# A change to a kernel

A Trainium2 kernel in raw Bass. Each change is traced through the code before it is run; then its result is given, and at the end why.

## The inputs

The reference program's inputs, by name, type and shape:

~~~text
L0_attn_a_x: float32 [4, 1024, 128]
L0_attn_a_Wk: float32 [128, 128]
L0_attn_a_Wq: float32 [128, 128]
L0_attn_a_Wv: float32 [128, 128]
L0_attn_a_Wo: float32 [128, 128]
L0_attn_a_bo: float32 [128]
L0_attn_a_kln_w: float32 [8]
L0_attn_a_kln_b: float32 [8]
L0_attn_a_qln_w: float32 [8]
L0_attn_a_qln_b: float32 [8]
L0_attn_b_ternary_factor_u: float32 [1024, 128]
L0_attn_b_ternary_factor_v: float32 [1024, 128]
L0_ffn_ln1_g: float32 [128]
L0_ffn_ln1_b: float32 [128]
L0_ffn_attn_w: float32 [128, 128]
L0_ffn_ln2_g: float32 [128]
L0_ffn_ln2_b: float32 [128]
L0_ffn_gate_w: float32 [8, 128]
L0_ffn_gate_proj: float32 [8, 512, 128]
L0_ffn_up_proj: float32 [8, 512, 128]
L0_ffn_down_proj: float32 [8, 128, 512]
~~~

## The kernel

This version passes the check below. Parts that the changes do not touch are left out, as marked.

~~~python
from contextlib import ExitStack
import concourse.bass as bass
from concourse import mybir
F32 = mybir.dt.float32
F32R = mybir.dt.float32r
BF16 = mybir.dt.bfloat16
U32 = mybir.dt.uint32
I32 = mybir.dt.int32
ALU = mybir.AluOpType
ACT = mybir.ActivationFunctionType
AX = mybir.AxisListType
P = 128
BATCH, SEQ, DIM = 4, 1024, 128
TILES = SEQ // P
ALL = BATCH * TILES
HALF = 512
EPS = 1e-5
HEADS, HD = 16, 8
GROUP = 4
GROUPS = HEADS // GROUP
STACK = P // GROUP
MASKED = -1e30
CH, RANK = 16, 64
# ... lines 24 to 28 left out
TOP = 2
# ... lines 30 to 35 left out
ROW = DIM + 2
DUMP = TOP * ALL * P
# ... lines 38 to 46 left out
    def __init__(self, eng, sem, base=0):
        self.eng, self.sem, self.base, self.n = eng, sem, base, 0
# ... lines 49 to 73 left out
    both = k["x_dev"][:, plain.start:twice.stop]
# ... lines 75 to 77 left out
    both = slice(plain.start, twice.stop)
# ... lines 79 to 95 left out
def setup_phase(nc, d, k):
    with ExitStack() as ctx, ExitStack() as phase:
# ... lines 98 to 100 left out
        def sem(name):
            sems.append(ctx.enter_context(nc.semaphore(name)))
            return sems[-1]
# ... lines 104 to 146 left out
        def _(act):
# ... lines 148 to 154 left out
            act.copy(plain_w[:, 0:DIM], small_turned[:, 0:DIM])
            act.wait_ge(row_zero, 1)
            act.copy(constant_row[:, P - 1:P], k["ln_cols"][:, 1:2]).then_inc(row_done, 1)
            act.wait_ge(gates_full, 1)
            act.copy(gained_w[:, DIM + EXPERTS:], gate_ps[:, 0:EXPERTS])
            act.copy(k["gate_bias"][:, :], gate_ps[:, EXPERTS:2 * EXPERTS]).then_inc(gates_done, 1)
            act.wait_ge(folded_full, 1)
            act.copy(plain_w[:, DIM:DIM + EXPERTS], gate_ps[:, 2 * EXPERTS:3 * EXPERTS]).then_inc(folded_done, 1)
# ... lines 163 to 165 left out
            act.copy(k["head_w"][:, :], weight_ps[:, 0:HEAD_COLS]).then_inc(copied, 1)
        @block.gpsimd
        def _(pool):
# ... lines 169 to 176 left out
            pool.memset(k["ones"][:, :], 1.0).then_inc(below_ones, 1)
# ... lines 178 to 183 left out
            pool.tensor_scalar(centring[:, :], k["ones"][:, :], -1.0 / DIM, None, ALU.mult).then_inc(centring_part, 1)
# ... lines 185 to 195 left out
        def _(dve):
# ... lines 197 to 199 left out
            dve.memset(k["v1"][:, :, :, HD + 1:STACK], 0.0)
# ... lines 201 to 222 left out
        def _(pe):
# ... lines 224 to 232 left out
            pe.matmul(row_numbers[:, 0:1], k["below"][:, :], k["ones"][:, 0:1], start=True, stop=True)
            pe.matmul(row_numbers[:, 1:1 + ALL], k["ones"][:, :], k["below"][:, 0:ALL],
# ... lines 235 to 238 left out
            pe.matmul(gate_ps[:, EXPERTS:2 * EXPERTS], k["ones"][:, :], gate_parts[:, 1, :], start=True, stop=True).then_inc(gates_full, 1)
# ... lines 240 to 248 left out
def attention_phase(nc, d, k):
    RINGS = 6
    HALVES_OF = 2
# ... lines 252 to 257 left out
    with ExitStack() as ctx, ExitStack() as phase:
# ... lines 259 to 261 left out
        def sem(name):
            sems.append(ctx.enter_context(nc.semaphore(name)))
            return sems[-1]
# ... lines 265 to 284 left out
        ones_column = k["ones"][:, 0:1]
# ... lines 286 to 327 left out
        MOVED = {4: HALF}
        def prob_cols(j, q0, q1):
            off = MOVED.get(j, 0)
# ... lines 331 to 419 left out
        def head_rows(h):
            return slice(h * STACK, (h + 1) * STACK)
# ... lines 422 to 426 left out
        def _(sp):
# ... lines 428 to 435 left out
            def spread(u, g, made):
                u.wait_emptied(sp, made)
                for h in range(GROUP):
                    rows = head_rows(h)
                    sp.dma_start(k_apart[g % 2][rows, h, :].bitcast(F32), kT[g % 2][rows, :].bitcast(F32)).then_inc(k_spread, 16)
# ... lines 441 to 468 left out
        def _(pe):
# ... lines 470 to 515 left out
            def weigh(u, b, g, j, made):
# ... lines 517 to 525 left out
                for q0, q1 in ((lo, max(lo, HALF)), (max(lo, HALF), SEQ)):
                    if q0 == q1:
                        continue
                    for h in range(GROUP):
                        mm = pe.matmul(o_acc[h * STACK:(h + 1) * STACK, q0:q1], v1[:, j, g * GROUP + h, :],
# ... lines 531 to 539 left out
            def project_out(u, n, turned):
                out = u.next()
                u.wait_empty(pe, turned)
# ... lines 543 to 545 left out
            def group(u, b, g, prev, prep, follows, shifted, high=None):
                G, nb = GROUPS * b + g, (b + 1 if g == GROUPS - 1 else b)
                ahead, last_of_prev = (g + 1) % GROUPS, u.n
                score_made, stacks, z_made, normed, turned, shifted_high = {}, [], [], [], [], high
                for what, n in sequence(g, prev, prep, follows):
# ... lines 551 to 573 left out
                    elif what == "turn_tokens":
                        turned.append(turn_tokens(u, n, normed[n]))
                    elif what == "project_out":
                        project_out(u, n, turned[n])
# ... lines 578 to 612 left out
            turned = [turn_tokens(u, n, normed[n]) for n in range(HALVES_OF)]
            for n in range(HALVES_OF):
                project_out(u, n, turned[n])
        @block.scalar
        def _(act):
# ... lines 618 to 626 left out
            def empty_z(u, tiles):
                src = u.next()
                u.wait_full(act)
                act.copy(zT[:, tiles[0] * P:(tiles[-1] + 1) * P], src[:, 0:len(tiles) * P]).then_inc(u.free(), 1)
            def projected(u, t):
                src = u.next()
                u.wait_full(act)
                act.copy(qk[:, t, :, :, :].rearrange("p a h s -> p (a h s)"), src[:, 0:2 * DIM])
                act.copy(v_next[:, t, :, :].rearrange("p h s -> p (h s)"), src[:, 2 * DIM:3 * DIM]).then_inc(u.free(), 1)
                return u.n
            def values(u, made):
                for n in made:
                    u.wait_emptied(act, n)
                act.copy(v1[:, :, :, 0:HD], v_next[:, :, :, :]).then_inc(v_ready, 1)
            def empty(u, dst):
                src = u.next()
                u.wait_full(act)
                act.copy(dst, src[:, :]).then_inc(u.free(), 1)
# ... lines 645 to 649 left out
            def empty_out(G):
                act.wait_ge(weighed, G + 1)
                act.copy(oT[:, :], o_acc[:, :]).then_inc(o_free, 1)
# ... lines 653 to 709 left out
        def _(pool):
# ... lines 711 to 713 left out
            def affine(nb, a, heads=slice(0, HEADS)):
                one = qk[:, :, a, heads, :]
                rows = [P, TILES, heads.stop - heads.start, HD]
                pool.wait_ge(rstd_ready, nb + 1)
                pool.tensor_tensor(one, one, qk_rstd[:, a, :, heads].unsqueeze(3).broadcast_to(rows), ALU.mult).then_inc(scaled_done, 1)
                for i in range(2):
                    w = k["ln_rows"][:, (2 * a + i) * HD:(2 * a + i + 1) * HD].unsqueeze(1).unsqueeze(1).broadcast_to(rows)
# ... lines 721 to 791 left out
        def _(dve):
# ... lines 793 to 818 left out
            def first_group(u, link):
                heads = slice(0, GROUP)
                rows = [P, TILES, GROUP, HD]
# ... lines 822 to 834 left out
                for a in range(2):
                    one = qk[:, :, a, heads, :]
                    ins = dve.tensor_tensor(one, one, qk_rstd[:, a, :, heads].unsqueeze(3).broadcast_to(rows), ALU.mult)
                link(ins)
                for i in range(2):
                    for a in range(2):
                        one = qk[:, :, a, heads, :]
                        w = k["ln_rows"][:, (2 * a + i) * HD:(2 * a + i + 1) * HD].unsqueeze(1).unsqueeze(1).broadcast_to(rows)
# ... lines 843 to 870 left out
            def normalise(u, link, g, n):
# ... lines 872 to 874 left out
                o = src[:, :].rearrange("p (t h s) -> p t h s", t=HALF_T, s=STACK)
# ... lines 876 to 970 left out
def moe_phase(nc, d, k, name, first_time, out_dram=None, first_half=0):
# ... lines 972 to 978 left out
    HALF_TILES = ALL // HALVES
# ... lines 980 to 988 left out
    with ExitStack() as ctx, ExitStack() as phase:
# ... lines 990 to 992 left out
        def sem(n):
            sems.append(ctx.enter_context(nc.semaphore(f"{name}_{n}")))
            return sems[-1]
# ... lines 996 to 1002 left out
        rows = [k["rows0"], sb("rows1", [P, HALF_TILES, ROW])]
# ... lines 1004 to 1032 left out
        flat_rows = [r[:, :, :].rearrange("p t e -> p (t e)") for r in rows]
# ... lines 1034 to 1093 left out
        def _(sp):
# ... lines 1095 to 1117 left out
            def bring_back(a):
# ... lines 1119 to 1121 left out
                rows = back_rows[0:DUMP, :].rearrange("(t p n) e -> p t n e", p=P, n=TOP)
                for g in range(HALF_GROUPS):
                    at = a * HALF_TILES + g * GTOK
                    sp.dma_start(landing(a, g).rearrange("p (t n e) -> p t n e", n=TOP, e=DIM),
                                 rows[:, at:at + GTOK, :, :]).then_inc(landed[a * HALF_GROUPS + g], 16)
            if first_time:
                sp.wait_ge(weight_full, CHUNKS)
                for rows, src in ((slice(0, RANK), "u"), (slice(RANK, P), "v")):
                    sp.dma_start(factors[rows], d[src].rearrange("(c r) z -> r c z", r=RANK)).then_inc(factors_in, 16)
# ... lines 1131 to 1150 left out
            def store(g):
                rows = out_dram.rearrange("b (n p) e -> p (b n) e", p=P)
                x = k["x"][:, :].rearrange("p (n e) -> p n e", e=DIM)
                sp.wait_ge(token_done, GTOK * (g + 1))
                sp.dma_start(rows[:, g * GTOK:(g + 1) * GTOK, :], x[:, g * GTOK:(g + 1) * GTOK, :]).then_inc(out_stored, 16)
# ... lines 1156 to 1164 left out
        def _(pe):
# ... lines 1166 to 1200 left out
            def count(a):
# ... lines 1202 to 1204 left out
                mm = pe.matmul(tally[a][:, FLAT:2 * FLAT], k["ones"][:, :], flat, start=True, stop=True)
                if not first_half:
                    mm = pe.matmul(tally[a][:, 2 * FLAT:2 * FLAT + P], k["ones"][:, :], k["below"][:, :], start=True, stop=True)
# ... lines 1208 to 1291 left out
        def _(act):
# ... lines 1293 to 1308 left out
            def keep_rows(a):
                act.wait_ge(second_scaled, a + 1 - first_half)
                for g in groups(a):
                    for t in range(GTOK):
                        at, mine = g * GTOK + t, g * GTOK + t - a * HALF_TILES
                        ins = act.activation(rows[a][:, mine, 0:DIM], h[:, at * DIM:(at + 1) * DIM], ACT.Identity,
                                             bias=away2[:, mine:mine + 1], scale=rstd2[:, mine:mine + 1])
                    ins.then_inc(norm_kept, 1)
            def weight_high(c):
                _, mat, cols = chunk(c)
                act.wait_ge(weight_full, c + 1)
                if mat == 2:
                    act.copy(w_down[:, cols], out[c % 2][:, :]).then_inc(down_taken, 1)
                else:
                    act.copy(w_hi[mat][:, cols], out[c % 2][:, :]).then_inc(weight_hi, 1)
# ... lines 1324 to 1355 left out
            if first_time:
                act.wait_ge(factors_in, 32)
                act.activation(k["uv"][:, :], k["uv"][:, :], ACT.Identity, scale=MSG_SCALE).then_inc(factors_scaled, 1)
                for i in range(FACTOR_PARTS):
                    act.wait_ge(factors_turned, i + 1)
                    act.copy(k["uvT"][:, i * HALF:(i + 1) * HALF], factor_bank[i][:, :]).then_inc(factors_kept, 1)
            act.wait_ge(gap_ready, 1)
            act.activation(ratio[:, :], second[:, :], ACT.Exp).then_inc(ratio_ready, 1)
            def high_rows(b):
# ... lines 1365 to 1367 left out
                act.copy(t_hi[b % 2][:, :], t32[b % 2][:, :]).then_inc(t_hi_ready, 1)
            def copy_turned(b):
# ... lines 1370 to 1373 left out
                act.copy(innerT[p][:, :], inner_turn[p][:, :]).then_inc(innerT_ready[p], 1)
# ... lines 1375 to 1390 left out
        def _(pool):
# ... lines 1392 to 1406 left out
            def send(a, j):
                t, n = j // TOP, j % TOP
                to = k["early_rows"][:, n, t:t + 1] if first_half and not a else row_of[:, n, a * HALF_TILES + t:a * HALF_TILES + t + 1]
                pool.indirect_dma_start(sent_rows[:, :], bass.IndirectOffsetOnAxis(ap=to, axis=0),
                                        rows[a][:, t, :], None).then_inc(sent[a], 16)
# ... lines 1412 to 1440 left out
        def _(dve):
# ... lines 1442 to 1517 left out
            def choose(a):
                mine = tiles(a)
                values, ours, others = logits[:, mine, :], pick[:, mine, :], other[:, mine, :]
                pick_first(ours, values, best[:, mine], rows[a][:, :, DIM + 1])
# ... lines 1522 to 1629 left out
            for a in range(first_half, HALVES):
                dve.tensor_copy(rows[a][:, :, DIM], k["sent_to"][:, tiles(a)])
# ... lines 1632 to 1691 left out
                    result(b - 2)
                if first_half and b == 0:
                    counts = scan(1)
                if first_half and b == 1:
                    upto = blocks_of(1, counts)
                if first_half and b == 2:
                    placed(1, upto)
                    rows_placed(1)
                if first_half and b == 4:
                    table_sums(1)
                if first_half and b == 5:
                    table_codes()
                if first_half and b == 6:
                    shares()
                if ADDS_FROM <= b < ADDS_FROM + ADDS_PAIR * HALF_TILES // 2:
                    add_beside(b - ADDS_FROM)
            for b in (NB - 2, NB - 1):
                result(b)
            if first_time:
                dve.wait_ge(token_done, HALF_TILES)
                link(stats_of(k["x"], HALF_TILES - 1))
                row_moments(dve, link, k["stats"][:, tiles(0), :], k["x_mean"][:, tiles(0)], k["x_dev"][:, tiles(0)], k["x_work"][:, :],
                            HALF_TILES).then_inc(var_ready, 1)
                dve.wait_ge(dev_ready, 4)
                dve.reciprocal(k["x_rstd"][:, tiles(0)], k["x_dev"][:, tiles(0)])
            if not first_time:
                for g in groups(1):
                    dve.wait_ge(landed[g], 16)
                    for n in range(TOP):
                        for t in range(g * GTOK, (g + 1) * GTOK):
                            add_choice(1, t - HALF_TILES, t, n)
        phase.close()
        clear_semaphores(nc, sems, not first_time)
# ... lines 1725 to 1731 stand in the diff
    ADDING = {(0, 0): 0, (0, 1): 1, (0, CH - 1): 2, (1, 0): 3}
    EARLY = ALL // HALVES
    EARLY_GROUPS = EARLY // GTOK
    COLS = GTOK * DIM
    ROUTED = BATCH // HALVES
    STEPS = ((0, 3), (3, 6), (6, 9), (9, 12), (12, 14), (14, 16))
    SCALED_AT, STEPS_FROM, SECOND_AT, KEPT_FROM = 2, 4, 11, 13
    COUNT_AT, SENT_FROM = 1, 3
    with ExitStack() as ctx, ExitStack() as phase:
        def sb(n, shape, dt=F32):
            return ctx.enter_context(nc.sbuf_tensor(f"m_{n}", shape, dt))
        sems = []
        def sem(n):
            sems.append(ctx.enter_context(nc.semaphore(f"m_{n}")))
            return sems[-1]
        def ps(n, width):
            return ctx.enter_context(nc.psum_tensor(f"m_{n}", [P, width], F32))
        mean, spread, work, dev, rstd = (sb(n, [P, ALL]) for n in ("mean", "spread", "work", "dev", "rstd"))
        swapped_uv = sb("swapped_uv", [P, CH * DIM])
        z = sb("z", [P, TILES, DIM])
        zT_hi, zT_lo = sb("zT_hi", [P, SEQ], F32R), sb("zT_lo", [P, SEQ], F32R)
        w_hi, w_lo = ([sb(f"{n}{i}", [P, P], F32R) for i in range(2)] for n in ("w_hi", "w_lo"))
        uv32 = sb("uv32", [P, SEQ])
        own, swapped_uv_st = ([sb(f"{n}{i}", [P, 2, SEQ], F32R) for i in range(2)] for n in ("own", "swap"))
        (own_hi, own_lo), (swap_hi, swap_lo) = ([[t[:, a, :] for t in both] for a in range(2)] for both in (own, swapped_uv_st))
        tok = [sb(f"tok{i}", [P, 2, TILES, RANK]) for i in range(2)]
        sig = [[sb(f"sig{i}{s}", [P, SEQ]) for s in range(2)] for i in range(2)]
        turned = [sb(f"turned{g}", [P, 4, 4, 8, STACK]) for g in range(2)]
        sigT = [sb(f"sigT{g}", [P, 4, 4, 8, STACK]) for g in range(2)]
        v1T_hi, v1T_lo, v2T_hi, v2T_lo = (sb(n, [P, HALF], F32R) for n in ("v1T_hi", "v1T_lo", "v2T_hi", "v2T_lo"))
        fin_hi, fin_lo = sb("fin_hi", [P, 2, DIM], F32R), sb("fin_lo", [P, 2, DIM], F32R)
        msgT = sb("msgT", [P, SEQ])
        rows0 = k["rows0"]
# ... lines 1765 to 1776 left out
        passed = sb("passed", [P, 2])
        raw_logits = sb("raw_logits", [P, EARLY, 2 * EXPERTS])
        logits = raw_logits[:, :, EXPERTS:]
        row_of32 = sb("row_of32", [P, TOP, EARLY])
        mean2, spread2, rstd2, away2, slope, first_at = (sb(n, [P, EARLY]) for n in ("mean2", "spread2", "rstd2", "away2", "slope", "first_at"))
        rank = sb("rank", [P, EXPERTS])
        blocks_int = sb("blocks_int", [P, EXPERTS], U32)
        parts, reach0, reach1 = (sb(n, [P, 2, EXPERTS]) for n in ("parts", "reach0", "reach1"))
        rest, jump = (sb(n, [P, EXPERTS]) for n in ("rest", "jump"))
        best, second, open_rows, half_blocks, firsts = (k[n] for n in ("best", "second", "open_rows", "half_blocks", "firsts"))
        f_ps = [ps(f"f_ps{s}", SEQ) for s in range(2)]
        v2_ps, v1_ps = ps("v2_ps", HALF), ps("v1_ps", HALF)
        unit = [ps(f"unit{i}", HALF) for i in range(2)]
        link_sem, var_ready, dev_ready, z_ready, z_full, zT_high, zT_ready = (
            sem(n) for n in ("link", "var_ready", "dev_ready", "z_ready", "z_full", "zT_high", "zT_ready"))
        w_high, w_ready, uv_full, uv_taken, lo_ready, tok_full, tok_taken = (
            sem(n) for n in ("w_high", "w_ready", "uv_full", "uv_taken", "lo_ready", "tok_full", "tok_taken"))
        f_full, sig_ready, p2_done, turn_ready, p1_done = (
            sem(n) for n in ("f_full", "sig_ready", "p2_done", "turn_ready", "p1_done"))
        v2_taken, v1_taken, fin_w_ready, fin_full, msg_added, msg_full, x_added = (
            sem(n) for n in ("v2_taken", "v1_taken", "fin_w_ready", "fin_full", "msg_added", "msg_full", "x_added"))
        factors_swapped, v2_high, v1_high, fin_high = (
            sem(n) for n in ("factors_swapped", "v2_high", "v1_high", "fin_high"))
        first_added, token_done = sem("first_added"), sem("token_done")
        half_stats, half_var, half_dev, half_scaled = (sem(n) for n in ("half_stats", "half_var", "half_dev", "half_scaled"))
        plain_part, plain_done, early_summed, rows_kept = (sem(n) for n in ("plain_part", "plain_done", "early_summed", "rows_kept"))
        head_normed, head_turned, head_normT_ready, head_product, head_taken, head_stats = (
            sem(n) for n in ("head_normed", "head_turned", "head_normT_ready", "head_product", "head_taken", "head_stats"))
        second_var, second_dev, second_scaled = (sem(n) for n in ("second_var", "second_dev", "second_scaled"))
        chosen_ready, counts_full, counts_taken, places_ready = (
            sem(n) for n in ("chosen_ready", "counts_full", "counts_taken", "places_ready"))
        landed = [sem(f"landed{i}") for i in range(2)]
        scattered = k["scattered", "f1"]
        sems.extend(scattered)
# ... lines 1811 to 1816 stand in the diff
        def natural(tile):
            return tile.rearrange("p (q s a) -> p q s a", q=2, a=STACK)
        def tile_of(tile, st):
            return tile[:, st * P:(st + 1) * P]
        def channels(eng, body):
            for b in range(BATCH):
                if b >= ROUTED:
                    for c in range(CH):
                        body(b, c, b * CH + c, c % 2)
                    continue
                for c in range(2):
                    body(b, c, b * CH + c, c)
                with eng.Fori(1, CH // 2 - 1) as cc:
                    for p in range(2):
                        body(b, 2 * cc + p, b * CH + 2 * cc + p, p)
                for c in (CH - 2, CH - 1):
                    body(b, c, b * CH + c, c % 2)
        def first(n):
            return isinstance(n, int) and n == 0
        def final(n):
            return isinstance(n, int) and n == CHANNELS - 1
        def at(c, number):
            return isinstance(c, int) and c == number
        def turned_step(b, c):
            return c - STEPS_FROM if b == ROUTED and STEPS_FROM <= c < STEPS_FROM + len(STEPS) else None
        def taken_step(b, c):
            return c - STEPS_FROM - 1 if b == ROUTED and STEPS_FROM < c <= STEPS_FROM + len(STEPS) else None
        def routed_at(b, c, number):
            return b == ROUTED and at(c, number)
        def sent_at(b, c, number):
            return b == ROUTED + 1 and at(c, number)
        @block.sync
        def _(sp):
            for to, of in ((slice(0, RANK), slice(RANK, P)), (slice(RANK, P), slice(0, RANK))):
                sp.dma_start(swapped_uv[to, :], k["uv"][of, :]).then_inc(factors_swapped, 16)
            def swap(m, p):
                sp.wait_ge(lo_ready, m + 1)
                dst, src = swapped_uv_st[p], own[p]
                sp.dma_start(dst[0:RANK, :, :].bitcast(F32), src[RANK:P, :, :].bitcast(F32)).then_inc(swapped[p], 16)
# ... lines 1856 to 1862 stand in the diff
                rows = k["back_rows"][0:DUMP, :].rearrange("(t p n) e -> p t n e", p=P, n=TOP)
                at = LATE + g * GTOK
                sp.dma_start(landing[g % 2][:, :, :, :], rows[:, at:at + GTOK, :, :]).then_inc(landed[g % 2], 16)
            swap(0, 0)
            for i, s in enumerate(scattered):
                sp.wait_ge(s, scattered_by(NB, i))
            for g in range(2):
                bring_back(g)
            def body(b, c, n, p):
                if b == 0 and at(c, CH - 2):
                    sp.wait_ge(token_done, 2 * GTOK)
                    for g in range(2, GROUPS_LATE):
                        bring_back(g)
                sp.wait_ge(turn_ready, 8 * n + 4)
                shuffle(n, 0, range(2))
                if not final(n):
                    swap(n + 1, 1 - p)
                shuffle(n, 0, range(2, 4))
                sp.wait_ge(turn_ready, 8 * n + 8)
                shuffle(n, 1, range(4))
            channels(sp, body)
        @block.tensor
        def _(pe):
            def turn_z(b):
                for i in range(2):
                    if b:
                        pe.wait_ge(msg_added, 2 * (b * CH - 3) + i + 1)
                    pe.wait_ge(z_ready, 2 * b + i + 1)
                    for t in range(4):
                        mm = pe.transpose(unit[i][:, t * P:(t + 1) * P], z[:, 4 * i + t, :], k["ident"][:, :])
                    mm.then_inc(z_full, 1)
            def factors(m, p, b, c):
                pe.wait_ge(w_ready, m + 1)
# ... lines 1896 to 1917 left out
            def count(n):
# ... lines 1919 to 1922 left out
                pe.matmul(unit[1][:, ROUTE:2 * ROUTE], k["ones"][:, :], flat, start=True, stop=True)
                pe.matmul(unit[1][:, 2 * ROUTE:2 * ROUTE + P], k["ones"][:, :], k["below"][:, :], start=True, stop=True).then_inc(counts_full, 1)
            def by_token(m):
                pe.wait_ge(uv_taken, 2 * m + 2)
                for t in range(TILES):
                    for a in range(2):
                        rows = slice(a * RANK, (a + 1) * RANK)
                        to, part = unit[a][:, t * RANK:(t + 1) * RANK], tile_of(uv32[rows, :], t)
                        if t:
                            mm = pe.transpose(to, part, k["ident"][rows, rows])
                        else:
                            mm = pe.matmul(to, part, k["ident"][rows, rows], start=True, stop=True)
                        if t == TILES - 1:
                            mm.then_inc(tok_full, 1)
            def forces(n, j, p):
                if j == 0:
                    pe.wait_ge(swapped[p], 16 * (n - p) + 32)
                if not (first(n) and j == 0):
                    pe.wait_ge(sig_ready, 8 * n + 2 * j)
                for lhs, rhs, start, stop in ((0, 1, True, False), (1, 1, False, False), (1, 0, False, True)):
                    for h in range(2):
                        cols = slice(h * HALF, (h + 1) * HALF)
                        for s in range(2):
                            rows = slice(s * RANK, (s + 1) * RANK)
                            u, v = ((own_lo, own_hi), (swap_lo, swap_hi))[s][lhs][p], ((swap_lo, swap_hi), (own_lo, own_hi))[s][rhs][p]
                            mm = pe.matmul(f_ps[s][:, cols], tile_of(u[rows, :], j + s * SIDE), v[rows, cols], start=start, stop=stop)
                mm.then_inc(f_full, 1)
            def onto_targets(n, j, p):
                if j == 0:
                    pe.wait_ge(tok_taken, 2 * n + 2)
                    if not first(n):
                        pe.wait_ge(v2_taken, n)
                pe.wait_ge(sig_ready, 8 * n + 2 * j + 2)
                for s in range(2):
                    for h in range(2):
                        mm = pe.matmul(v2_ps[h * RANK:(h + 1) * RANK, :], tok[p][:, 0, j + s * SIDE, :],
# ... lines 1959 to 1965 stand in the diff
                    for h in range(2):
                        mm = pe.matmul(v1_ps[h * RANK:(h + 1) * RANK, g * 2 * P:(g + 1) * 2 * P], tok[p][:, 1, jj, :],
                                       sigT[g][:, :, 2 * h:2 * h + 2, jj, :].rearrange("p i s a -> p s i a"), start=(jj == 0), stop=(jj == TILES - 1))
                mm.then_inc(p1_done, 1)
            def message(n, taken, count):
                pe.wait_ge(v1_taken, 2 * n + 2)
                pe.wait_ge(v2_taken, n + 1)
                pe.wait_ge(fin_w_ready, n + 1)
                for i in range(2):
                    pe.wait_ge(taken, count + i)
                for part, w, src in ((0, fin_lo, v1T_hi), (0, fin_hi, v1T_hi), (0, fin_hi, v1T_lo),
                                     (1, fin_lo, v2T_hi), (1, fin_hi, v2T_hi), (1, fin_hi, v2T_lo)):
                    for s in range(2):
                        rows = slice(s * RANK, (s + 1) * RANK)
                        last = part == 1 and src is v2T_lo
                        mm = pe.matmul(unit[s][:, :], w[rows, part ^ s, :], src[rows, :], start=(part == 0 and w is fin_lo), stop=last)
                        if last:
                            mm.then_inc(fin_full, 1)
            def turn_message(b):
                pe.wait_ge(msg_added, 2 * (b + 1) * CH)
                for i in range(2):
                    if b + 1 < BATCH:
                        pe.wait_ge(uv_taken, 2 * ((b + 1) * CH + 2) + i + 1)
                    for t in range(4):
                        mm = pe.transpose(unit[i][:, t * P:(t + 1) * P], msgT[:, (4 * i + t) * P:(4 * i + t + 1) * P], k["ident"][:, :])
                    mm.then_inc(msg_full, 1)
            turn_z(0)
            factors(0, 0, 0, 0)
            by_token(0)
            def body(b, c, n, p):
                turned, taken = turned_step(b, c), taken_step(b, c)
                forces(n, 0, p)
                if not first(n):
# ... lines 1999 to 2014 left out
                if turned is not None:
                    head_turn(n + 1, turned)
                if not first(n):
                    onto_sources(n - 1, 1, 1 - p)
                if turned is not None:
                    pe.wait_ge(head_normT_ready, turned + 1)
# ... lines 2021 to 2026 left out
                onto_targets(n, 2, p)
                if not first(n):
                    if final(n):
                        message(n - 1, msg_added, 2 * (n - 2) + 1)
                    else:
                        message(n - 1, tok_taken, 2 * (n + 1) + 1)
                if at(c, CH - 2) and b + 1 < BATCH:
                    turn_z(b + 1)
            channels(pe, body)
            onto_targets(CHANNELS - 1, 3, 1)
            for g in range(2):
                onto_sources(CHANNELS - 1, g, 1)
            message(CHANNELS - 1, msg_added, 2 * (CHANNELS - 2) + 1)
            turn_message(BATCH - 1)
        @block.scalar
        def _(act):
            def deviation(i):
                mine = slice(i * LATE, (i + 1) * LATE)
                act.wait_ge(var_ready, i)
                act.activation(dev[:, mine], spread[:, mine], ACT.Sqrt).then_inc(dev_ready, 1)
            def high_z(b):
                for i in range(2):
                    act.wait_ge(z_full, 2 * b + i + 1)
                    act.copy(permuted(zT_hi[:, :], i), natural(unit[i][:, :])).then_inc(zT_high, 1)
            def empty_factors(m, p):
                if not first(m):
                    act.wait_ge(lo_ready, m)
                for i in range(2):
                    cols = slice(i * HALF, (i + 1) * HALF)
                    act.wait_ge(uv_full, 2 * m + i + 1)
                    act.copy(uv32[:, cols], unit[i][:, :])
                    act.copy(own_hi[p][:, cols], unit[i][:, :]).then_inc(uv_taken, 1)
            def empty_tokens(m, p):
# ... lines 2060 to 2065 stand in the diff
                    act.wait_ge(p2_done, 4 * n + j - 1)
                    act.wait_ge(turn_ready, 8 * n + 2 * j - 2)
                for s in range(2):
                    act.activation(sig[j % 2][s][:, :], f_ps[s][:, :], ACT.Sigmoid).then_inc(sig_ready, 1)
            def high_targets(n):
                act.wait_ge(p2_done, 4 * n + 4)
                if not first(n):
                    act.wait_ge(fin_full, 2 * n)
                act.copy(v2T_hi[:, :], v2_ps[:, :]).then_inc(v2_high, 1)
            def high_sources(n, g):
                act.wait_ge(p1_done, 2 * n + g + 1)
                cols = slice(g * 2 * P, (g + 1) * 2 * P)
                act.copy(v1T_hi[:, cols], v1_ps[:, cols]).then_inc(v1_high, 1)
            def head_rows(i):
                if i:
                    act.wait_ge(head_turned, i)
                act.wait_ge(half_scaled, 1)
                twice = half_columns(0)[2].start
                for j, t in enumerate(range(*STEPS[i])):
                    ins = act.activation(head_norm[:, j * DIM:(j + 1) * DIM], k["x"][:, t * DIM:(t + 1) * DIM], ACT.Identity,
                                         bias=k["x_away"][:, t:t + 1], scale=k["x_rstd"][:, twice + t:twice + t + 1])
                ins.then_inc(head_normed, 1)
            def head_turned_rows(i):
                act.wait_ge(head_turned, i + 1)
                if i:
                    act.wait_ge(head_product, i)
                cols = slice(0, (STEPS[i][1] - STEPS[i][0]) * P)
                act.activation(head_normT[:, cols], unit[0][:, cols], ACT.Identity, bias=k["ident"][:, P - 1:P],
                               scale=k["below"][:, P - 1:P]).then_inc(head_normT_ready, 1)
            def keep_rows(i):
                act.wait_ge(early_summed, i // 2 + 1)
                act.wait_ge(second_scaled, 1)
                for t in range(2 * i, 2 * i + 2):
                    ins = act.activation(rows0[:, t, 0:DIM], rows0[:, t, 0:DIM], ACT.Identity, bias=away2[:, t:t + 1], scale=rstd2[:, t:t + 1])
                ins.then_inc(rows_kept, 1)
            high_z(0)
            empty_factors(0, 0)
            empty_tokens(0, 0)
            def body(b, c, n, p):
                turned = turned_step(b, c)
                if b == 1 and at(c, CH - 2):
                    deviation(1)
                sigmoids(n, 0)
# ... lines 2109 to 2114 stand in the diff
                if turned is not None:
                    head_rows(turned)
                if routed_at(b, c, SECOND_AT + 1):
                    act.wait_ge(second_var, 1)
                    act.activation(rstd2[:, :], spread2[:, :], ACT.Sqrt).then_inc(second_dev, 1)
                if isinstance(c, int) and 0 <= (b - ROUTED) * CH + c - KEPT_FROM < EARLY // 2:
                    keep_rows((b - ROUTED) * CH + c - KEPT_FROM)
                sigmoids(n, 1)
                if not final(n):
                    empty_factors(n + 1, 1 - p)
                sigmoids(n, 2)
                if turned is not None:
                    head_turned_rows(turned)
                if not first(n):
# ... lines 2129 to 2138 stand in the diff
        @block.gpsimd
        def _(pool):
            def low_factors(m, p):
                pool.wait_ge(uv_taken, 2 * m + 2)
                pool.tensor_tensor(own_lo[p][:, :], uv32[:, :], own_hi[p][:, :].bitcast(F32), ALU.subtract).then_inc(lo_ready, 1)
            def message_weights(n, c):
                if not first(n):
                    pool.wait_ge(fin_full, 2 * n)
                sides = [k["uv"][:, ds(c * DIM, DIM)], swapped_uv[:, ds(c * DIM, DIM)]]
                pool.tensor_tensor(passed[:, 0:1], k["ones"][:, 0:1], k["ones"][:, 0:1], ALU.add)
                for i, src in enumerate(sides):
                    ins = pool.tensor_tensor(fin_hi[:, i, :], src, k["ones"][:, :], ALU.mult)
                ins.then_inc(fin_high, 1)
                pool.wait_ge(fin_high, n + 1)
                pool.tensor_tensor(passed[:, 1:2], k["ones"][:, 0:1], k["ones"][:, 0:1], ALU.add)
                for i, src in enumerate(sides):
                    ins = pool.tensor_tensor(fin_lo[:, i, :], src, fin_hi[:, i, :].bitcast(F32), ALU.subtract)
                ins.then_inc(fin_w_ready, 1)
            def over_row(column):
                return column.unsqueeze(2).broadcast_to([P, GTOK, DIM])
            def group_of(g):
                return rows0[:, g * GTOK:(g + 1) * GTOK, 0:DIM], k["x"][:, g * COLS:(g + 1) * COLS].rearrange("p (t e) -> p t e", e=DIM)
            def plain_rows(g):
                own, xs = group_of(g)
                mine = slice(g * GTOK, (g + 1) * GTOK)
                pool.wait_ge(half_scaled, 1)
                pool.tensor_tensor(own, xs, over_row(k["x_mean"][:, mine]), ALU.subtract).then_inc(plain_part, 1)
                pool.wait_ge(plain_part, g + 1)
                pool.tensor_tensor(own, own, over_row(k["x_rstd"][:, mine]), ALU.mult).then_inc(plain_done, 1)
            def add_rows(g):
                own, xs = group_of(g)
                pool.wait_ge(head_taken, 2 * len(STEPS))
                pool.tensor_tensor(xs, xs, own, ALU.add).then_inc(early_summed, 1)
            def send(j):
                t, choice = divmod(j, TOP)
                pool.wait_ge(places_ready, 1)
                pool.wait_ge(rows_kept, t // 2 + 1)
                pool.indirect_dma_start(k["sent_rows", "f2"][:, :], bass.IndirectOffsetOnAxis(ap=k["early_rows"][:, choice, t:t + 1], axis=0),
                                        rows0[:, t, :], None).then_inc(k["sent", "f2"][0], 16)
            low_factors(0, 0)
            pool.wait_ge(factors_swapped, 32)
            def body(b, c, n, p):
                if not first(n):
                    message_weights(n - 1, (c - 1) % CH if isinstance(c, int) else c - 1)
                if not final(n):
                    low_factors(n + 1, 1 - p)
                if b == ROUTED and STEPS_FROM <= c < STEPS_FROM + EARLY_GROUPS:
                    plain_rows(c - STEPS_FROM)
                if b == ROUTED and SECOND_AT <= c < SECOND_AT + EARLY_GROUPS:
                    add_rows(c - SECOND_AT)
                if b == ROUTED + 1 and SENT_FROM <= c < SENT_FROM + EARLY_SENDS:
                    send(c - SENT_FROM)
            channels(pool, body)
            message_weights(CHANNELS - 1, CH - 1)
        @block.vector
        def _(dve):
            flat_stats = k["stats"][:, :, :].rearrange("p t s -> p (t s)")
            link = Link(dve, link_sem)
            def moments(i):
                mine = slice(i * LATE, (i + 1) * LATE)
                row_moments(dve, link, k["stats"][:, mine, :], mean[:, mine], spread[:, mine], work[:, mine], LATE).then_inc(var_ready, 1)
            def scale(i):
                mine = slice(i * LATE, (i + 1) * LATE)
                dve.wait_ge(dev_ready, i)
                link(dve.reciprocal(rstd[:, mine], dev[:, mine]))
            def add_experts(g, i):
                dve.wait_ge(landed[g % 2], 16 * (g // 2 + 1))
                done = g * GTOK + 2 * i
                for n in range(TOP):
                    for t in range(2):
                        token = LATE + done + t
                        xs = k["x"][:, token * DIM:(token + 1) * DIM]
                        if n:
                            dve.wait_ge(first_added, done + t + 1)
                        dve.scalar_tensor_tensor(out=xs, in0=landing[g % 2][:, 2 * i + t, n, :], scalar=k[("share", "ratio")[n]][:, token:token + 1],
                                                 in1=xs, op0=ALU.mult, op1=ALU.add).then_inc((first_added, token_done)[n], 1)
                for t in range(2):
                    token = LATE + done + t
                    dve.wait_ge(token_done, done + t + 1)
                    ins = dve.bn_stats(flat_stats[:, token * 6:(token + 1) * 6], k["x"][:, token * DIM:(token + 1) * DIM])
                return ins
            def normalise(b):
                if b == BATCH // HALVES:
                    scale(1)
                if b:
                    dve.wait_ge(z_full, 2 * b)
                means, rstds = (k["x_mean"], k["x_rstd"]) if b < BATCH // HALVES else (mean, rstd)
                for t in range(TILES):
                    n = b * TILES + t
                    ins = dve.tensor_scalar(z[:, t, :], k["x"][:, n * DIM:(n + 1) * DIM], means[:, n:n + 1], rstds[:, n:n + 1],
                                            ALU.subtract, ALU.mult)
                    if t % 4 == 3:
                        ins.then_inc(z_ready, 1)
            def low_z(b):
                for i in range(2):
                    dve.wait_ge(zT_high, 2 * b + i + 1)
                    dve.tensor_tensor(permuted(zT_lo[:, :], i), natural(unit[i][:, :]), permuted(zT_hi[:, :].bitcast(F32), i),
                                      ALU.subtract).then_inc(zT_ready, 1)
            def weights(m, c, p):
                if not (isinstance(m, int) and m < 2):
                    dve.wait_ge(uv_full, 2 * m - 2)
                src = k["uvT"][:, ds(c * P, P)]
                dve.tensor_scalar(w_hi[p][:, :], src, 1.0, None, ALU.mult).then_inc(w_high, 1)
                dve.wait_ge(w_high, m + 1)
                dve.tensor_tensor(w_lo[p][:, :], src, w_hi[p][:, :].bitcast(F32), ALU.subtract).then_inc(w_ready, 1)
# ... lines 2244 to 2250 stand in the diff
                dve.wait_ge(v2_high, n + 1)
                dve.tensor_tensor(v2T_lo[:, :], v2_ps[:, :], v2T_hi[:, :].bitcast(F32), ALU.subtract).then_inc(v2_taken, 1)
            def empty_sources(n, g):
                dve.wait_ge(v1_high, 2 * n + g + 1)
                cols = slice(g * 2 * P, (g + 1) * 2 * P)
                dve.tensor_tensor(v1T_lo[:, cols], v1_ps[:, cols], v1T_hi[:, cols].bitcast(F32), ALU.subtract).then_inc(v1_taken, 1)
            def add_message(n, fresh):
                for i in range(2):
                    mine = msgT[:, :].rearrange("p (q s a) -> p s q a", q=4, a=STACK)[:, i * SIDE:(i + 1) * SIDE, :, :]
                    more = unit[i][:, :].rearrange("p (s q a) -> p s q a", s=SIDE, a=STACK)
                    dve.wait_ge(fin_full, 2 * n + i + 1)
                    if fresh:
                        ins = dve.tensor_copy(mine, more)
                    else:
                        dve.wait_ge(msg_added, 2 * n)
                        ins = dve.tensor_tensor(mine, mine, more, ALU.add)
                    ins.then_inc(msg_added, 1)
            def add_to_x(b):
                for i in range(2):
                    dve.wait_ge(msg_full, 2 * b + i + 1)
                    x4 = k["x"][:, b * TILES * DIM + i * HALF:b * TILES * DIM + (i + 1) * HALF]
                    dve.tensor_tensor(x4, x4, unit[i][:, :], ALU.add).then_inc(x_added, 1)
                if b == BATCH - 1:
                    return
                dve.wait_ge(x_added, 2 * b + 2)
                for t in range(b * TILES, (b + 1) * TILES):
                    ins = dve.bn_stats(flat_stats[:, t * 6:(t + 1) * 6], k["x"][:, t * DIM:(t + 1) * DIM])
                if b == BATCH // HALVES - 1:
                    ins.then_inc(half_stats, 1)
            def head_sums(i):
                t0, t1 = STEPS[i]
                own = rows0[:, t0:t1, 0:DIM]
                product = unit[1][:, 0:(t1 - t0) * HEAD_COLS].rearrange("p (t e) -> p t e", e=HEAD_COLS)
# ... lines 2284 to 2450 left out
            empty_targets(CHANNELS - 1)
            for g in range(2):
                empty_sources(CHANNELS - 1, g)
            add_message(CHANNELS - 1, False)
# ... lines 2455 to 2457 left out
def hybrid_kernel(nc, d, out):
# ... lines 2459 to 2466 left out
    with ExitStack() as whole:
# ... lines 2468 to 2470 left out
        allocate(whole, k, {"x": ([P, ALL * DIM], F32),
# ... lines 2472 to 2476 left out
                            "below": ([P, P], F32), "ones": ([P, P], F32), "sent_to": ([P, ALL], F32)})
        with ExitStack() as attention:
            allocate(attention, k, {"ident16": ([P, P], BF16), "mask": ([P, P], BF16),
# ... lines 2480 to 2483 left out
                                    "v1": ([P, TILES, HEADS, STACK], F32), "q_st": ([P, TILES, HEADS, STACK], F32),
                                    "k_st": ([P, TILES, HEADS, STACK], F32)})
# ... lines 2486 to 2519 left out
~~~

## The check

Each version is built for the chip and then run in the instruction-level simulator with its race detector on. The run must end, and the outputs must be finite and agree with the reference within bounds. A version can fail by a data race, a semaphore race, a deadlock, NaN or inf, wrong values, a read of memory that it has not written, or a refusal by the build. The simulator fills memory that was never written with NaN and refuses most reads of bytes that still belong to an earlier tile.

## Change 1, to the kernel above

~~~diff
--- before.py
+++ after.py
@@ -1725,7 +1725,7 @@
 def message_phase(nc, k):
     PAIRS = TILES // 2
     SIDE = TILES // 2
-    MOVES = 16
+    MOVED = 16 * 12
     CHANNELS = BATCH * CH
     LATE = ALL // HALVES
     GROUPS_LATE = (ALL - LATE) // GTOK
@@ -1811,6 +1811,7 @@
         sems.extend(k["sent", "f1"])
         swapped = [sem(f"swapped{i}") for i in range(2)]
         shuffled = [sem(f"shuffled{g}") for g in range(2)]
+        kept_in = [sem(f"kept_in{g}") for g in range(2)]
         block = phase.enter_context(nc.Block())
         def permuted(tile, h):
             return tile.rearrange("p (s q a) -> p q s a", s=TILES, a=STACK)[:, 2 * h:2 * h + 2, :, :]
@@ -1856,7 +1857,7 @@
                 sp.dma_start(dst[RANK:P, :, HALF:SEQ].bitcast(F32), src[0:RANK, :, HALF:SEQ].bitcast(F32)).then_inc(swapped[p], 16)
             def shuffle(n, g, groups):
                 for i in groups:
-                    for j in range(4):
+                    for j in (j for j in range(4) if j != i):
                         sp.dma_start(sigT[g][j * STACK:(j + 1) * STACK, i, :, :, :],
                                      turned[g][i * STACK:(i + 1) * STACK, j, :, :, :]).then_inc(shuffled[g], 16)
             def bring_back(g):
@@ -1959,7 +1960,8 @@
                                        sig[j % 2][s][:, h * HALF:(h + 1) * HALF], start=(j == 0 and s == 0), stop=(j == PAIRS - 1 and s == 1))
                 mm.then_inc(p2_done, 1)
             def onto_sources(n, g, p):
-                pe.wait_ge(shuffled[g], 256 * n + 256)
+                pe.wait_ge(shuffled[g], MOVED * n + MOVED)
+                pe.wait_ge(kept_in[g], n + 1)
                 if not (first(n) and g == 0):
                     pe.wait_ge(v1_taken, 2 * n + g)
                 for jj in range(TILES):
@@ -2060,6 +2062,12 @@
                 for i in range(2):
                     act.wait_ge(tok_full, 2 * m + i + 1)
                     act.copy(tok[p][:, i, :, :].rearrange("p t r -> p (t r)"), unit[i][:, :]).then_inc(tok_taken, 1)
+            def keep_in(n, g):
+                act.wait_ge(turn_ready, 8 * n + 4 * (g + 1))
+                for i in range(4):
+                    rows = slice(i * STACK, (i + 1) * STACK)
+                    ins = act.copy(sigT[g][rows, i, :, :, :], turned[g][rows, i, :, :, :])
+                ins.then_inc(kept_in[g], 1)
             def sigmoids(n, j):
                 act.wait_ge(f_full, 4 * n + j + 1)
                 if not (first(n) and j < 2):
@@ -2109,6 +2117,7 @@
                 if not first(n):
                     high_targets(n - 1)
                     high_sources(n - 1, 0)
+                    keep_in(n - 1, 1)
                 if routed_at(b, c, SCALED_AT + 1):
                     act.wait_ge(half_var, 1)
                     half_deviations(act, k, 0).then_inc(half_dev, 1)
@@ -2129,10 +2138,12 @@
                     high_sources(n - 1, 1)
                 if not final(n):
                     empty_tokens(n + 1, 1 - p)
+                keep_in(n, 0)
                 sigmoids(n, 3)
                 if at(c, CH - 2) and b + 1 < BATCH:
                     high_z(b + 1)
             channels(act, body)
+            keep_in(CHANNELS - 1, 1)
             high_targets(CHANNELS - 1)
             high_sources(CHANNELS - 1, 0)
             high_sources(CHANNELS - 1, 1)
@@ -2244,7 +2255,8 @@
             def turn(n, j, s):
                 g, q = j // 2, 2 * s + j % 2
                 if j % 2 == 0 and s == 0 and not first(n):
-                    dve.wait_ge(shuffled[g], 256 * n)
+                    dve.wait_ge(shuffled[g], MOVED * n)
+                    dve.wait_ge(kept_in[g], n)
                 dve.wait_ge(sig_ready, 8 * n + 2 * j + s + 1)
                 dve.transpose(turned[g][:, :, q, :, :], sig[j % 2][s][:, :].rearrange("p (t j a) -> p j t a", j=4, a=STACK)).then_inc(turn_ready, 1)
             def empty_targets(n):
~~~

### Trace

1. The hunks in order.
   - Line 1725: `MOVES = 16` becomes `MOVED = 16 * 12` = 192, local to `message_phase`.
   - Line 1811: two new semaphores `kept_in[0..1]`, made through `sem()`.
   - Line 1856: `shuffle` skips `j == i`, touching `sigT[g]`, `turned[g]` and the count of `shuffled[g]`.
   - Line 1959: `onto_sources` waits `MOVED * n + MOVED` on `shuffled[g]` and `n + 1` on `kept_in[g]`.
   - Line 2060: new ScalarE helper `keep_in(n, g)` makes four copies from `turned[g]` to `sigT[g]`.
   - Lines 2109, 2129: `keep_in(n - 1, 1)` follows `high_sources(n - 1, 0)`; `keep_in(n, 0)` precedes `sigmoids(n, 3)`; `keep_in(CHANNELS - 1, 1)` follows the loop.
   - Line 2244: `turn` waits `MOVED * n` and `kept_in[g] >= n`.

2. Do the copies move the right blocks? The DMA moves `turned[g][i rows, j]` to `sigT[g][j rows, i]`. At j = i this is `turned[rows, i]` to `sigT[rows, i]` with rows 32i..32i+31, exactly the copy in `keep_in`. Both tiles are `[P, 4, 4, 8, STACK]` fp32, so each operand is [32, 4, 8, 32], 1024 contiguous elements per partition. Starts are 0, 32, 64 and 96, and input and output share their partitions. ScalarE may read and write SBUF. Twelve DMA blocks and four copies fill all 16 blocks, with disjoint bytes, so no stale or unwritten block remains.

3. DMA count. `shuffle(n, 0, range(2))` issues 2 x 3 = 6 and `range(2, 4)` six more; group 1 issues 12 in one call. Each adds 16, giving 192 per channel. For n = 0 the PE waits 192, for n = 30 it waits 5952, for n = 63 it waits 12288; the total after 64 channels is 12288. Could channel n+1's increments fill a wait for channel n? SP issues them only after `turn_ready` for n+1. `turn(n+1, ...)` first waits `shuffled[g] >= MOVED * (n+1)`, the full total so far. The Trainium skill's DMA page warns about partial completions sharing one semaphore; here every wait is the complete sum of all that may be in flight.

4. Count of `kept_in`. `keep_in(n, 0)` runs in each of 64 bodies: 64 increments. `keep_in(n - 1, 1)` runs in bodies 1..63, skipped by `if not first(n)` in body 0, then once after the loop: 64. The last waits are `n + 1` = 64 for both groups. Only ScalarE increments them. One increment rides on the fourth copy; the skill's PSUM page calls the ScalarE queue strict FIFO, which gives start order. For completion, the neighbouring `empty_factors` likewise copies `uv32` and then increments on the `own_hi` copy, and readers of both use that count. The engine's element pipeline is fixed-rate and all four copies have equal shape, so the last one ends last.

5. Does the copy read finished data? `keep_in(n, 0)` waits `8n + 4`: turns j = 0, 1 for s = 0, 1, all group 0. `keep_in(n - 1, 1)` waits `8(n-1) + 8` = 8n, which includes j = 2, 3 of n-1. The partial counts cannot be met by later turns, because one VectorE queue increments them in order.

6. Does VectorE overwrite `turned` while ScalarE reads? `turn(n, 0, 0)` waits `kept_in[0] >= n`, so `keep_in(n - 1, 0)` is done. `turn(n, 2, 0)` waits `kept_in[1] >= n`, so `keep_in(n - 1, 1)` is done. The other turns of a group follow these on VectorE. The DMA reads remain covered by `shuffled`.

7. Does ScalarE overwrite `sigT` while PE still reads the previous channel? For group 0, `keep_in(n, 0)` follows `high_sources(n - 1, 1)`, which waits `p1_done >= 2(n-1) + 2` = 2n. Both `onto_sources(n-1, *)` are complete. For group 1, `keep_in(n - 1, 1)` follows `high_sources(n - 1, 0)`, waiting `p1_done >= 2n - 1`. That count includes `onto_sources(n-2, 1)`, the earlier reader. After the loop, body 63 has already waited 126, covering `onto_sources(62, 1)`. At n = 0 there is no earlier reader in this phase. These closures depend on the `high_sources` neighbours, which remain ahead of both calls.

8. PE reads after the write: `onto_sources(n, g)` needs `kept_in[g] >= n + 1`, which is `keep_in(n, g)`. The DMA writers still follow PE's old reads: `turn_ready` 8n+4 needs `sigmoids(n, 1)`, placed after `high_sources(n - 1, 0)`; 8n+8 needs `sigmoids(n, 3)`, placed after `high_sources(n - 1, 1)`.

9. Can the new waits close a cycle? `keep_in(n, 0)` waits turn count 8n+4, and the next call, `sigmoids(n, 3)`, waits `8n + 2*3 - 2` = 8n+4: nothing added, at n = 0 too. `keep_in(n - 1, 1)` waits 8n, which `sigmoids(n, 1)` also waits, but now ahead of `half_deviations`, `head_rows` and `keep_rows`. Could VectorE need one of those before `turn(n - 1, 3, 1)`? The order of its body is left out. The turn itself needs `sig_ready` 8n, reached by `sigmoids(n-1, 3)` in the previous body.

10. PE against ScalarE in body n. PE blocks in `onto_sources(n - 1, 1)` on `kept_in[1] >= n`. ScalarE ahead of that needs `f_full` 4n+1, `p2_done` 4n, `fin_full` 2(n-1) and `p1_done` 2n-1. `message(n - 2)` stands in body n-1, and `forces(n, 0)` opens body n; `onto_targets(n - 1, 3)` and `onto_sources(n - 1, 0)` are not printed, but `high_sources(n - 1, 0)` feeds `v1_taken` `2(n-1) + 1`, already required by `onto_sources(n - 1, 1)`. So the producers lie earlier. VectorE's new waits are implied by `sig_ready`: `turn(n, 2, 0)` needs `sigmoids(n, 2)`, which ScalarE runs after `keep_in(n - 1, 1)`. At the tail, `keep_in(63, 1)` needs 512 turns, and the last sigmoids precede it.

11. Names and space. `MOVED` in `attention_phase` is a separate local dictionary. The printed parts use no `MOVES` and no other wait on `shuffled`; unprinted lines cannot be checked. Two semaphores and no buffer are added; `sem()` puts them into `sems`. The loop-variable arithmetic has the form already used by other waits.

12. Weighing. Counts, coverage and all hazard directions close. The riskiest new access is the write of `sigT[1]` by `keep_in(n - 1, 1)`, closed by `act.wait_ge(p1_done, 2 * n + g + 1)` in the preceding `high_sources`. The residual risk is a cycle through the unprinted VectorE order. The forecast is a pass.

Verdict before the run: it passes the check (chance of passing: 88 in 100).

### Result

The version passed the check.

## Why change 1 passed

A near version failed with a data race:

~~~text
RaceCondition: Serialization hazard (Pool instruction with Q7 core 2 reading SBUF partitions 32-47 then Pool instruction with Q7 core 0 reading SBUF partitions 32-47): the earlier instruction is Pool instruction #577 and engine Pool is only synchronized with Pool instructions through #575 when the current instruction issues; two Q7 cores both reading, or both writing, the same 16 SBUF partitions at the same time can corrupt data and hang the Pool engine (seen on trn2 hardware). Make the Pool engine wait for the earlier instruction's completion before it issues the current one.
Earlier instruction:
[cut]
~~~

From that version to this one (the hunks that bear on the fault; 4 others are left out):

~~~diff
--- before.py
+++ after.py
@@ -2063,4 +2063,10 @@
                     act.wait_ge(tok_full, 2 * m + i + 1)
                     act.copy(tok[p][:, i, :, :].rearrange("p t r -> p (t r)"), unit[i][:, :]).then_inc(tok_taken, 1)
+            def keep_in(n, g):
+                act.wait_ge(turn_ready, 8 * n + 4 * (g + 1))
+                for i in range(4):
+                    rows = slice(i * STACK, (i + 1) * STACK)
+                    ins = act.copy(sigT[g][rows, i, :, :, :], turned[g][rows, i, :, :, :])
+                ins.then_inc(kept_in[g], 1)
             def sigmoids(n, j):
                 act.wait_ge(f_full, 4 * n + j + 1)
@@ -2157,11 +2166,4 @@
                     ins = pool.tensor_tensor(fin_lo[:, i, :], src, fin_hi[:, i, :].bitcast(F32), ALU.subtract)
                 ins.then_inc(fin_w_ready, 1)
-            def keep_in(n, g):
-                pool.wait_ge(turn_ready, 8 * n + 4 * (g + 1))
-                pool.tensor_tensor(passed[:, 0:1], k["ones"][:, 0:1], k["ones"][:, 0:1], ALU.add)
-                for i in range(4):
-                    rows = slice(i * STACK, (i + 1) * STACK)
-                    ins = pool.tensor_copy(sigT[g][rows, i, :, :, :], turned[g][rows, i, :, :, :])
-                ins.then_inc(kept_in[g], 1)
             def over_row(column):
                 return column.unsqueeze(2).broadcast_to([P, GTOK, DIM])
~~~

The place most likely to break is the engine that moves the diagonal blocks. In this version it is ScalarE: `ins = act.copy(sigT[g][rows, i, :, :, :], turned[g][rows, i, :, :, :])`. ScalarE has no Q7 cores, so operands that start at 32, 64 or 96 cannot put two cores on one slice.

The near version ran the same four blocks as `pool.tensor_copy`. Its message reports an earlier instruction whose core 2 read partitions 32-47 and a later one whose core 0 read them. Cores are counted from the operand's start, so core 0 on 32-47 means a start at 32, which is the copy with `i` = 1. Core 2 there means a start at 0, likely the `passed[:, 0:1]` add ahead of the four copies, which reads column 0 of `ones` on all 128 partitions; the cut message does not name the pair. Only instructions through #575 were waited for, and #577 was not. The deciding rule comes from the message: two cores reading the same 16 partitions need a completion wait between them.

The other orders hold too. `high_sources` waits on `p1_done` before `sigT` is overwritten, `turn` waits on `kept_in[g]` before `turned` is overwritten, and `onto_sources` waits on both `shuffled[g]` and `kept_in[g]`.

The trace in hindsight. The forecast was right. Step 7 recounts: `high_sources(n - 1, 1)` waits 2n and `high_sources(n - 1, 0)` waits 2n - 1, past the 2n - 2 that `onto_sources(n-2, 1)` completes. Steps 3, 4 and 10 also recount: 12 × 16 = 192, 64 × 192 = 12288, 64 increments per `kept_in`, and 8 × 63 + 8 = 512 turns. 

Step 4's "the last one ends last" is an inference; the Trainium skill calls ScalarE strict FIFO. Step 9 rested on VectorE's left-out order and step 10 on left-out PE lines; the pass settles both for the simulator. Chip behaviour was not run. The trace never weighed the engine choice that the near version shows to matter.

To carry over. When copies of 32-partition blocks are placed on Pool, count the Q7 cores from each operand's start partition against the Pool instructions just before and look for a completion wait; when they are placed on ScalarE instead, check that every reader and overwriter of those blocks waits for the copy's own count, or for a count raised behind it, as the next `keep_in` does through `p1_done`.
